# A change to a kernel

A Trainium2 kernel in raw Bass. Each change is traced through the code before it is run; then its result is given, and at the end why.

## The inputs

From the reference program:

~~~python
kernel_name = 'mk_sandwich_d1_jaxref_r4_ac2704'
_drawn_inputs = setup_inputs
def setup_inputs(seed: int=0):
    np.random.seed(seed)
    _w = jnp.asarray
    def _L0_attn_setup():
        import jax, jax.numpy as jnp
        import numpy as np
        DIM = 256
        HEADS = 16
        EPS = 1e-12
        key = jax.random.key(seed)
        ks = jax.random.split(key, 6)
        b, n, dim, h = (2, 512, DIM, HEADS)
        x = jax.random.normal(ks[0], (b, n, dim), dtype=jnp.float32)
        w_qkv = jax.random.normal(ks[1], (3 * dim, dim), dtype=jnp.float32) / np.sqrt(dim)
        w_out = jax.random.normal(ks[2], (dim, dim), dtype=jnp.float32) / np.sqrt(dim)
        b_out = jax.random.normal(ks[3], (dim,), dtype=jnp.float32) * 0.02
        norm_g = jnp.ones((1, h, 1, 1), dtype=jnp.float32)
        norm_b = jnp.zeros((1, h, 1, 1), dtype=jnp.float32)
        return {'x': x, 'w_qkv': w_qkv, 'w_out': w_out, 'b_out': b_out, 'norm_g': norm_g, 'norm_b': norm_b}
    _L0_attn_in = _L0_attn_setup()
    def _L0_ffn_setup():
        import jax, jax.numpy as jnp
        import numpy as np
        B, SEQ, DIM = (2, 1024, 256)
        E, S = (8, 128)
        HID = 4 * DIM
        SCALE = DIM ** 0.5
        def rmsnorm(x, gamma):
            n = jnp.linalg.norm(x, axis=-1, keepdims=True)
            return x / jnp.maximum(n, 1e-12) * SCALE * gamma
        key = jax.random.key(seed)
        ks = jax.random.split(key, 4)
        w_init = lambda k, shape: jax.random.normal(k, shape, dtype=jnp.float32) * 0.02
        return {'x': jax.random.normal(ks[0], (B, SEQ, DIM), dtype=jnp.float32), 'norm_gamma': jnp.ones((DIM,), jnp.float32), 'slot_norm_gamma': jnp.ones((DIM,), jnp.float32), 'slot_embeds': jax.random.normal(ks[1], (E, S, DIM), dtype=jnp.float32), 'w1': w_init(ks[2], (E, DIM, HID)), 'b1': jnp.zeros((E, HID), jnp.float32), 'w2': w_init(ks[3], (E, HID, DIM)), 'b2': jnp.zeros((E, DIM), jnp.float32)}
    _L0_ffn_in = _L0_ffn_setup()
    _d = {'L0_attn_x': _L0_attn_in['x'], 'L0_attn_w_qkv': _L0_attn_in['w_qkv'], 'L0_attn_w_out': _L0_attn_in['w_out'], 'L0_attn_b_out': _L0_attn_in['b_out'], 'L0_attn_norm_g': _L0_attn_in['norm_g'], 'L0_attn_norm_b': _L0_attn_in['norm_b'], 'L0_ffn_norm_gamma': _L0_ffn_in['norm_gamma'], 'L0_ffn_slot_norm_gamma': _L0_ffn_in['slot_norm_gamma'], 'L0_ffn_slot_embeds': _L0_ffn_in['slot_embeds'], 'L0_ffn_w1': _L0_ffn_in['w1'], 'L0_ffn_b1': _L0_ffn_in['b1'], 'L0_ffn_w2': _L0_ffn_in['w2'], 'L0_ffn_b2': _L0_ffn_in['b2']}
    _x0 = _d['L0_attn_x']
    _d['L0_attn_x'] = jax.random.normal(jax.random.fold_in(jax.random.key(seed), 1), (8, 512, 256), dtype=_x0.dtype)
    del _x0
    return _d
def setup_inputs(seed=0):
    import zlib
    import numpy as np
    out = dict(_drawn_inputs(seed))
    spreads = {'L0_attn_norm_g': (1.0, 0.2),
     'L0_attn_norm_b': (0.0, 0.1),
     'L0_ffn_norm_gamma': (1.0, 0.2),
     'L0_ffn_slot_norm_gamma': (1.0, 0.2),
     'L0_ffn_b1': (0.0, 0.1),
     'L0_ffn_b2': (0.0, 0.1)}
    factors = {'L0_attn_b_out': 4.533}
    for name, (base, spread) in spreads.items():
        noise = np.random.default_rng([zlib.crc32(name.encode()), seed]).standard_normal(out[name].shape)
        drawn = base * np.exp(spread * noise) if base else spread * noise
        out[name] = jnp.asarray(drawn.astype(out[name].dtype))
    for name, factor in factors.items():
        out[name] = (out[name] * factor).astype(out[name].dtype)
    return out
~~~

## The kernel

This version passes the check below. Parts that the changes do not touch are left out, as marked.

~~~python
from contextlib import ExitStack
import concourse.bass as bass
from concourse import mybir
from concourse.bass import ds
F32 = mybir.dt.float32
F32R = mybir.dt.float32r
ALU = mybir.AluOpType
ACT = mybir.ActivationFunctionType
AX = mybir.AxisListType
def attention_then_soft_moe(nc, x, wqkv_t, wout_t, bout, norm_g, norm_b, gamma, slot_gamma,
                            slots_in, w1, b1, w2, b2, identity, head_mask, head_pick, out):
    P = 128
    B, N, D = x.shape
    E, _, HID = w1.shape
    S = slots_in.shape[1]
    NT = N // P
    KD = D // P
    KH = HID // P
    HALVES = 2
    EH = E // HALVES
    BH = B // HALVES
    HALF = BH * S
    DZ = D + 2
    HPT = head_pick.shape[1]
    RING = 4
    XRING = 4
    LN_EPS = 1e-5
    NORM_EPS = 1e-12
    ROOT_D = float(D) ** 0.5
    PASSES = [(0, 0), (0, 1), (1, 0)]
    assert S == P and N == 512 and D == 256 and B == 8 and E == 8 and HALF == 512
    x2_dram = nc.dram_tensor("x2_scratch", [B, N, D], F32, kind="Internal").ap()
    comb_dram = nc.dram_tensor("combine_scratch", [B, E, P, N], F32, kind="Internal").ap()
    def token_tiles(ap):
        return ap.rearrange("b (t p) d -> p (b t) d", p=P)
# ... lines 36 to 39 left out
    with ExitStack() as ctx:
        def sem(name):
            return ctx.enter_context(nc.semaphore(name))
        def sb_in(scope):
            return lambda name, shape, dt=F32: scope.enter_context(nc.sbuf_tensor(name, shape, dt))
# ... lines 45 to 100 left out
        with ExitStack() as scope:
# ... lines 102 to 112 left out
            disp = sb("disp", [P, RING, N])
            disp_r = sb("disp_r", [P, 2, HALVES, NT, EH * S], F32R)
            run_min = sb("run_min", [P, N])
            tok_min = sb("tok_min", [P, NT])
# ... lines 117 to 125 left out
        with ExitStack() as scope:
# ... lines 127 to 129 left out
            comb_r = sb("comb_r", [P, RING, 2, N], F32R)
            eo_r = sb("eo_r", [P, 2, 2, E, DZ], F32R)
            x2_d = sb("x2_d", [P, 2, NT, D])
            mix = sb("mix", [P, 2, NT, D])
# ... lines 134 to 137 left out
        bank = [ctx.enter_context(nc.psum_tensor(f"bank{i}", [P, 512], F32)) for i in range(8)]
# ... lines 139 to 179 left out
        qT_ready = sem("qT_ready")
        gq_in_psum = sem("gq_in_psum")
        qGq_ready = sem("qGq_ready")
        o_in_psum = sem("o_in_psum")
        norm_in_psum = sem("norm_in_psum")
        norm_clamped = sem("norm_clamped")
        norm_rooted = sem("norm_rooted")
        norm_inverted = sem("norm_inverted")
        o_scaled = sem("o_scaled")
        oT_in_psum = sem("oT_in_psum")
        oT_hi = sem("oT_hi")
        oT_split = sem("oT_split")
        proj_in_psum = sem("proj_in_psum")
        proj_ready = sem("proj_ready")
        p_stats = sem("p_stats")
        p_aggr = sem("p_aggr")
        p_std = sem("p_std")
        p_rstd = sem("p_rstd")
        p_normed = sem("p_normed")
        x2_ready = sem("x2_ready")
        x2_stats = sem("x2_stats")
        x2_aggr = sem("x2_aggr")
        x2_kept = sem("x2_kept")
        y_rooted = sem("y_rooted")
        y_step = sem("y_step")
        y_scaled = sem("y_scaled")
        y_ready = sem("y_ready")
        y_hi = sem("y_hi")
        y_split = sem("y_split")
        yT_in_psum = sem("yT_in_psum")
        yT_hi = sem("yT_hi")
        yT_ready = sem("yT_ready")
        logits_in_psum = sem("logits_in_psum")
        logits_kept = sem("logits_kept")
        disp_exp = sem("disp_exp")
        disp_inv = sem("disp_inv")
        disp_normed = sem("disp_normed")
        dispT_in_psum = sem("dispT_in_psum")
        disp_hi = sem("disp_hi")
        disp_split = sem("disp_split")
        slots_in_psum = sem("slots_in_psum")
        slots_ready = sem("slots_ready")
        run_min_step = sem("run_min_step")
        min_in_psum = sem("min_in_psum")
        tok_min_ready = sem("tok_min_ready")
        diag_ready = sem("diag_ready")
        shift_in_psum = sem("shift_in_psum")
        comb_shifted = sem("comb_shifted")
        comb_exp = sem("comb_exp")
        w_hi = sem("w_hi")
        w_split = sem("w_split")
        sl_hi = sem("sl_hi")
        sl_split = sem("sl_split")
        h_in_psum = sem("h_in_psum")
        h_act = sem("h_act")
        h_hi = sem("h_hi")
        h_split = sem("h_split")
        eo_steps = sem("eo_steps")
        eo_ready = sem("eo_ready")
        eo_padded = sem("eo_padded")
        eor_hi = sem("eor_hi")
        eor_split = [sem(f"eor_split{h}") for h in range(HALVES)]
        comb_hi = sem("comb_hi")
        comb_split = sem("comb_split")
        comb_used = sem("comb_used")
        z_inv = sem("z_inv")
        mix_ready = sem("mix_ready")
        m_stats = sem("m_stats")
        m_aggr = sem("m_aggr")
        m_std = sem("m_std")
        m_rstd = sem("m_rstd")
        m_normed = sem("m_normed")
        out_ready = sem("out_ready")
        N_CONSTS = 9
        N_WEIGHTS = 2
        PAIRS = B // 2
        def attention_finished(eng):
            eng.wait_ge(x2_kept, B)
            eng.wait_ge(x2_stored, 16 * B)
            eng.wait_ge(snT_ready, KD * HALVES)
        def weights_finished(eng):
            eng.wait_ge(slots_ready, B * HALVES * KD)
            eng.wait_ge(comb_exp, B * E)
            for r in range(RING):
                eng.wait_ge(comb_stored[r], 16 * B * E // RING)
        def experts_finished(eng):
            eng.wait_ge(eo_steps, E * HALVES * KH)
            eng.wait_ge(eo_ready, E * HALVES)
        def alone(eng):
            eng.nop(nofuse=True)
        def x_rows(b, t, n):
            return xin[:, ds((b % XRING) * NT + t, n), :]
        def eo_rows(b):
            return slots_eo[:].rearrange("p (e f) n -> p e (f n)", f=HALVES)[:, :, ds(b * D, D)]
        def rest_of_eo(eng, b, u, h):
            eng.wait_ge(eor_hi, b + 1)
            if not (isinstance(b, int) and b < 2):
                eng.wait_ge(comb_used, (b - 1) * E)
            alone(eng)
            es = slice(h * EH, (h + 1) * EH)
            eng.tensor_tensor(eo_r[:, u, 1, es, 0:D], eo_rows(b)[:, es], eo_r[:, u, 0, es, 0:D].bitcast(F32),
                              ALU.subtract).then_inc(eor_split[h], 1)
        def y_of(b):
            return y[:, ds(b % 2, 1)].rearrange("p a t d -> p (a t) d")
        block = ctx.enter_context(nc.Block())
        @block.sync
        def _(sp):
            def load_x(b):
                sp.dma_start(xin[:, ds((b % XRING) * NT, NT), :], x_v[:, ds(b * NT, NT), :]).then_inc(x_loaded, 16)
            load_x(0)
            sp.dma_start(ident[:], identity).then_inc(ident_loaded, 16)
            sp.dma_start(wqkvT[:], wqkv_t.rearrange("(k p) o -> p k o", p=P)).then_inc(weights_loaded, 16)
            sp.wait_ge(x_loaded, 16)
            load_x(1)
            sp.dma_start(woutT[:], wout_t.rearrange("(k p) o -> p k o", p=P)).then_inc(weights_loaded, 16)
            sp.dma_start(mask[:], head_mask).then_inc(consts_loaded, 16)
            sp.dma_start(head_sel[:], head_pick).then_inc(consts_loaded, 16)
            sp.dma_start(g_col[:], norm_g).then_inc(consts_loaded, 16)
            sp.dma_start(b_col[:], norm_b).then_inc(consts_loaded, 16)
            sp.dma_start(bout_bc[:], bout.to_broadcast([P, D])).then_inc(consts_loaded, 16)
            sp.dma_start(gam[:], gamma).then_inc(consts_loaded, 16)
            sp.dma_start(sgam[:], slot_gamma).then_inc(consts_loaded, 16)
            sp.dma_start(se, slots_in.rearrange("e s d -> s e d")).then_inc(se_loaded, 16)
            sp.dma_start(b1_sb[:], b1).then_inc(consts_loaded, 16)
            sp.dma_start(b2_bc[:], b2.to_broadcast([P, E, D])).then_inc(consts_loaded, 16)
            def store_x2(b):
                sp.wait_ge(x2_ready, b + 1)
                sp.dma_start(x2_v[:, ds(b * NT, NT), :], proj[:]).then_inc(x2_stored, 16)
            for b in (2, 3):
                sp.wait_ge(x_loaded, 16 * b)
                load_x(b)
            with sp.Fori(4, B) as b:
                sp.wait_ge(x_loaded, 16 * b)
                alone(sp)
                store_x2(b - 4)
                load_x(b)
            with sp.Fori(B - 4, B) as b:
                store_x2(b)
            attention_finished(sp)
            def load_weights(e):
                sp.dma_start(w1_raw, w1_v[:, ds(e * KD, KD), :]).then_inc(w_loaded, 16)
                sp.dma_start(w2_raw, w2_v[:, ds(e * KH, KH), :]).then_inc(w_loaded, 16)
            def load_x2(b):
                sp.dma_start(x2[:], x2_v[:, ds(b * NT, NT), :]).then_inc(x2_loaded, 16)
            def store_combine(b, m):
                sp.wait_ge(comb_exp, b * E + m + 1)
                sp.dma_start(comb_v[:, ds(b * E + m, 1), :], comb[:, m % RING:m % RING + 1, :])\
                    .then_inc(comb_stored[m % RING], 16)
            load_x2(0)
            sp.wait_ge(y_ready, 1)
            load_x2(1)
            load_weights(0)
            with sp.Fori(1, B - 1) as b:
                sp.wait_ge(y_ready, b + 1)
                load_x2(b + 1)
                for m in range(E):
                    store_combine(b - 1, m)
            for b in (B - 2, B - 1):
                for m in range(E):
                    store_combine(b, m)
            weights_finished(sp)
            with sp.Fori(1, E) as e:
                sp.wait_ge(w_split, 2 * e)
                load_weights(e)
            sp.wait_ge(w_split, 2 * E)
            def load_combine(b, u):
                sp.dma_start(comb_in[u], comb_v[:, ds(b * E, E), :]).then_inc(comb_loaded[u], 16)
            def load_residual(b, u):
                sp.dma_start(x2_d[:, u], x2_v[:, ds(b * NT, NT), :]).then_inc(x2d_loaded[u], 16)
            def store_out(b, u):
                sp.wait_ge(out_ready, b + 1)
                sp.dma_start(out_v[:, ds(b * NT, NT), :], mix[:, u]).then_inc(out_stored[u], 16)
            load_combine(0, 0)
            experts_finished(sp)
            load_combine(1, 1)
            for u in range(2):
                load_residual(u, u)
            def next_combine(b, u):
                sp.wait_ge(comb_split, (b + 1) * E)
                load_combine(b + 2, u)
            def store_and_reload(b, u):
                store_out(b, u)
                load_residual(b + 2, u)
            next_combine(0, 0)
            next_combine(1, 1)
            store_and_reload(0, 0)
            with sp.Fori(1, PAIRS - 1) as it:
                for u in range(2):
                    next_combine(2 * it + u, u)
                    store_and_reload(2 * it + u - 1, 1 - u)
            store_and_reload(B - 3, 1)
# ... lines 371 to 378 left out
        def _(pool):
            def add_x(b):
                pool.wait_ge(p_normed, b + 1)
                alone(pool)
                nc.gpsimd.tensor_tensor(proj[:], proj[:], x_rows(b, 0, NT), ALU.add).then_inc(x2_ready, 1)
# ... lines 384 to 386 left out
            def normalise_dispatch(b, m):
                pool.wait_ge(disp_inv, b * E + m + 1)
                alone(pool)
                nc.gpsimd.tensor_scalar(disp[:, m % RING, :], disp[:, m % RING, :], rz_disp[:, m:m + 1], 1.0,
                                        ALU.mult, ALU.mult).then_inc(disp_normed, 1)
            def rest_of_y(b, k):
                pool.wait_ge(y_hi, b * KD + k + 1)
                alone(pool)
                cols = slice(k * P, (k + 1) * P)
                nc.gpsimd.tensor_tensor(y_r[:, 1, :, cols], y_of(b)[:, :, cols], y_r[:, 0, :, cols].bitcast(F32),
                                        ALU.subtract).then_inc(y_split, 1)
            def weights_of(b):
                for m in range(E):
                    if m in (4, 6):
                        rest_of_y(b, m // 2 - 2)
                    normalise_dispatch(b, m)
# ... lines 403 to 406 left out
            def add_residual(b, u):
                pool.wait_ge(x2d_loaded[u], 16 * (b // 2 + 1))
                pool.wait_ge(m_normed, b + 1)
                alone(pool)
                nc.gpsimd.tensor_tensor(mix[:, u], mix[:, u], x2_d[:, u], ALU.add).then_inc(out_ready, 1)
# ... lines 412 to 419 left out
        def _(pe):
            pe.wait_ge(ident_loaded, 16)
            def transpose_xn(b, first):
                pe.wait_ge(xn_ready, b + 1)
                if not first:
                    pe.wait_ge(cw_ready, b)
                for k in range(KD):
                    for t in range(NT):
                        last = pe.transpose(bank[k][:, t * P:(t + 1) * P], xn[:, t, k * P:(k + 1) * P], ident[:])
                    last.then_inc(xnT_in_psum, 1)
# ... lines 430 to 464 left out
            def queries(b):
                pe.wait_ge(xnT_split, b + 1)
                pe.wait_ge(attn_w_split, 1)
                steps = [(k, i, j) for k in range(KD) for i, j in PASSES]
                for h in range(KD):
                    for n, (k, i, j) in enumerate(steps):
                        last = pe.matmul(bank[h][:, :], wqkv_r[:, i, k, h * P:(h + 1) * P], xnT_r[:, j, k, :],
                                         start=(n == 0), stop=(n == len(steps) - 1))
                    last.then_inc(qT_in_psum, 1)
            def gram_times_q(b, first):
                pe.wait_ge(heads_ready, b + 1)
                if first:
                    pe.wait_ge(snT_ready, KD * HALVES)
                else:
                    pe.wait_ge(oT_split, b)
                for h in range(KD):
                    last = pe.matmul(bank[4 + h][:, :], heads[:, h, 0, :], qT[:, h, :], start=True, stop=True)
                last.then_inc(gq_in_psum, 1)
            def outputs(b, first):
                if not first:
                    pe.wait_ge(proj_ready, b)
                for t in range(NT):
                    for h in range(KD):
                        at = (t % 2) * D + h * P
                        last = pe.matmul(bank[6 + t // 2][:, at:at + P], qT[:, h, t * P:(t + 1) * P],
                                         heads[:, h, 1, :], start=True, stop=True)
                last.then_inc(o_in_psum, 1)
            def norms(b):
                pe.wait_ge(qGq_ready, b + 1)
                for t in range(NT):
                    for h in range(KD):
                        at = (t * KD + h) * HPT
                        last = pe.matmul(bank[3][:, at:at + HPT], qGq[:, h, t * P:(t + 1) * P], head_sel[:],
                                         start=True, stop=True)
                last.then_inc(norm_in_psum, 1)
            def transpose_o(b):
                pe.wait_ge(o_scaled, b + 1)
                for h in range(KD):
                    for t in range(NT):
                        last = pe.transpose(bank[4 + h][:, t * P:(t + 1) * P], o_tok[:, t, h * P:(h + 1) * P], ident[:])
                    last.then_inc(oT_in_psum, 1)
            def projection(b):
                pe.wait_ge(oT_split, b + 1)
                steps = [(h, i, j) for h in range(KD) for i, j in PASSES]
                for t in range(NT):
                    for n, (h, i, j) in enumerate(steps):
                        last = pe.matmul(bank[6 + t // 2][:, (t % 2) * D:(t % 2 + 1) * D],
                                         oT_r[:, i, h, t * P:(t + 1) * P], wout_r[:, j, h, :],
                                         start=(n == 0), stop=(n == len(steps) - 1))
                last.then_inc(proj_in_psum, 1)
            def transpose_slots():
                for h in range(HALVES):
                    pe.wait_ge(se_normed, h + 1)
                    for k in range(KD):
                        for e in range(EH):
                            last = pe.transpose(bank[4 + 2 * h + k][:, e * S:(e + 1) * S],
                                                se[:, h * EH + e, k * P:(k + 1) * P], ident[:])
                        last.then_inc(seT_in_psum, 1)
            def attention(b, front=True, back=True, first_back=False):
# ... lines 524 to 568 left out
            def transpose_dispatch(b, m, first=False):
                pe.wait_ge(disp_normed, b * E + m + 1)
                if m >= 2 or not first:
                    pe.wait_ge(disp_split, b * E + m - 1)
                for t in range(NT):
                    last = pe.transpose(bank[2 + m % 2][:, t * S:(t + 1) * S], disp[:, m % RING, t * P:(t + 1) * P],
                                        ident[:])
                last.then_inc(dispT_in_psum, 1)
            fill_steps = [(t, i, j) for t in range(NT) for i, j in PASSES]
            def fill_slots(b, h, k, part, first=False):
                if part == 0:
                    pe.wait_ge(disp_split, b * E + (h + 1) * EH)
                    pe.wait_ge(y_split, b * KD + k + 1)
                    if h > 0 or not first:
# ... lines 583 to 590 left out
            def transpose_min(b, last=False):
                pe.wait_ge(run_min_step, (b + 1) * (E - 1))
                if not last:
                    pe.wait_ge(yT_ready, (b + 1) * KD + 1)
                for t in range(NT):
                    done = pe.transpose(bank[6][:, t * P:(t + 1) * P], run_min[:, t * P:(t + 1) * P], ident[:])
                done.then_inc(min_in_psum, 1)
            def spread_shift(b, last=False):
                pe.wait_ge(diag_ready, (b + 1) * NT)
                if last:
                    pe.wait_ge(comb_shifted, b * E)
                else:
                    pe.wait_ge(yT_ready, (b + 2) * KD)
                pe.matmul(bank[7][:, :], ones_r[:], diag[:].rearrange("p t n -> p (t n)"), start=True, stop=True)\
                    .then_inc(shift_in_psum, 1)
            def leftover(b, m, first=False, last=False):
                if m == 0:
                    transpose_min(b, last)
                if m < 2:
                    transpose_dispatch(b, E - 2 + m, first)
                if m < 6:
                    h, k = divmod(m // 2 + 1, KD)
                    fill_slots(b, h, k, m % 2, first)
                if m == 0:
                    spread_shift(b, last)
# ... lines 616 to 662 left out
            def expert(e, q, first=False):
                for i in range(HALVES * KH):
                    hidden(e, q, i, first)
                    if i >= 2:
                        expert_out(e, q, i - 2, first)
                    elif not first:
                        expert_out(e - 1, 1 - q, HALVES * KH - 2 + i)
# ... lines 670 to 677 left out
            def combine(b, u):
                if not (isinstance(b, int) and b < 2):
                    pe.wait_ge(mix_ready, b - 1)
                for m in range(E):
                    if m % EH == 0:
                        pe.wait_ge(eor_split[m // EH], b + 1)
                    pe.wait_ge(comb_split, b * E + m + 1)
                    for t in range(NT):
                        for n, (i, j) in enumerate(PASSES):
                            last = pe.matmul(bank[4 * u + t][:, 0:DZ], comb_r[:, m % RING, i, t * P:(t + 1) * P],
                                             eo_r[:, u, j, m, :], start=(m == 0 and n == 0),
                                             stop=(m == E - 1 and n == 2))
                    last.then_inc(comb_used, 1)
# ... lines 691 to 697 left out
        def _(sc):
            act_fn = nc.scalar.activation
            def norm_slots():
                sc.wait_ge(se_loaded, 16)
                for e in range(E):
                    if e:
                        sc.wait_ge(se_squared, e)
                    act_fn(se_sq[:], se[:, e, :], ACT.Square, bias=zero_col[:], accum_out=se_sum[:, e:e + 1])\
                        .then_inc(se_squared, 1)
                sc.wait_ge(se_squared, E)
                act_fn(se_scale[:], se_sum[:], ACT.Sqrt, bias=zero_col[:]).then_inc(se_rooted, 1)
            def round_slots():
                sc.wait_ge(se_step, 3)
                for h in range(HALVES):
                    for k in range(KD):
                        sc.wait_ge(seT_in_psum, h * KD + k + 1)
                        act_fn(snT[:, 0, k, h * EH * S:(h + 1) * EH * S], bank[4 + 2 * h + k][:, :], ACT.Copy,
                               scale=both_gam[:, k:k + 1]).then_inc(snT_hi, 1)
            def root_x(b):
                sc.wait_ge(x_aggr, b + 1)
                act_fn(rstd[:], mv[:, :, 1], ACT.Sqrt, bias=eps_ln[:]).then_inc(x_std, 1)
            def round_xn(b, first=False):
                sc.wait_ge(xn_ready, b + 1)
                if not first:
                    sc.wait_ge(gram_in_psum, b)
                act_fn(xn_r[:, 0], xn[:], ACT.Copy).then_inc(xn_hi, 1)
            def round_xnT(b, first):
                if not first:
                    sc.wait_ge(qT_in_psum, b * KD)
                    sc.wait_ge(sums_in_psum, b)
                for k in range(KD):
                    sc.wait_ge(xnT_in_psum, b * KD + k + 1)
                    act_fn(xnT_r[:, 0, k, :], bank[k][:, :], ACT.Identity, bias=zero_col[:],
                           accum_out=xsum[:, k:k + 1]).then_inc(xnT_hi, 1)
            def round_gram(b, first):
                sc.wait_ge(gram_in_psum, b + 1)
                if not first:
                    sc.wait_ge(cw_in_psum, b * KD)
                act_fn(gram_r[:, 0], bank[2][:, :].rearrange("p (k d) -> p k d", k=KD), ACT.Copy)\
                    .then_inc(gram_hi, 1)
            def keep_cw(b, first):
                if not first:
                    sc.wait_ge(heads_in_psum, b)
                for k in range(KD):
                    sc.wait_ge(cw_in_psum, b * KD + k + 1)
                    last = act_fn(cw[:, k, :], bank[k][:, :], ACT.Copy)
                last.then_inc(cw_ready, 1)
            def keep_qT(b, first):
                if not first:
                    sc.wait_ge(o_in_psum, b)
                    sc.wait_ge(qGq_ready, b)
                for h in range(KD):
                    sc.wait_ge(qT_in_psum, b * KD + h + 1)
                    act_fn(qT[:, h, :], bank[h][:, :], ACT.Copy).then_inc(qT_ready, 1)
            def root_norm(b):
                sc.wait_ge(norm_clamped, b + 1)
                act_fn(nrm[:], nrm[:], ACT.Sqrt, bias=zero_col[:]).then_inc(norm_rooted, 1)
            def round_oT(b, first):
                if not first:
                    sc.wait_ge(proj_in_psum, b)
                for h in range(KD):
                    sc.wait_ge(oT_in_psum, b * KD + h + 1)
                    alone(sc)
                    act_fn(oT_r[:, 0, h, :], bank[4 + h][:, :], ACT.Identity, bias=vb[:, ds(b % 2, 1), h:h + 1]
                           .rearrange("p a c -> p (a c)")).then_inc(oT_hi, 1)
            def root_proj(b):
                sc.wait_ge(p_aggr, b + 1)
                act_fn(rstd2[:], mv2[:, :, 1], ACT.Sqrt, bias=eps_ln[:]).then_inc(p_std, 1)
# ... lines 766 to 786 left out
            sc.wait_ge(weights_loaded, 16 * N_WEIGHTS)
            act_fn(wqkv_r[:, 0], wqkvT[:], ACT.Copy)
            act_fn(wout_r[:, 0], woutT[:], ACT.Copy).then_inc(attn_w_hi, 1)
            attention(0, back=False, end=False)
            norm_slots()
# ... lines 792 to 801 left out
            def round_yT(b, first=False):
                for k in range(KD):
                    sc.wait_ge(yT_in_psum, b * KD + k + 1)
                    if k == 0 and not first:
                        sc.wait_ge(logits_in_psum, b * E)
                    act_fn(yT_r[:, 0, k, :], bank[6 + k][:, :], ACT.Copy).then_inc(yT_hi, 1)
            def round_y(b, k, first=False):
                if k == 0:
                    sc.wait_ge(y_ready, b + 1)
                if not first:
                    sc.wait_ge(slots_in_psum, (b * HALVES - 1) * KD + k + 1)
                cols = slice(k * P, (k + 1) * P)
                act_fn(y_r[:, 0, :, cols], y_of(b)[:, :, cols], ACT.Copy).then_inc(y_hi, 1)
            def exp_dispatch(b, m, first):
                sc.wait_ge(logits_kept, b * E + m + 1)
                if m >= RING or not first:
                    sc.wait_ge(dispT_in_psum, b * E + m - RING + 1)
                act_fn(disp[:, m % RING, :], neg_lt[:, m, :], ACT.Exp, bias=neg_max[:, m:m + 1], scale=-1.0,
                       accum_out=z_disp[:, m:m + 1]).then_inc(disp_exp, 1)
            def round_dispatch(b, m, first):
                sc.wait_ge(dispT_in_psum, b * E + m + 1)
                h = m // EH
                if m % EH == 0 and not first:
                    sc.wait_ge(slots_in_psum, ((b - 1) * HALVES + h + 1) * KD)
                act_fn(disp_r[:, 0, h, :, (m % EH) * S:(m % EH + 1) * S],
                       bank[2 + m % 2][:, :].rearrange("p (t s) -> p t s", t=NT), ACT.Copy).then_inc(disp_hi, 1)
            def keep_slots(b, h, k):
                sc.wait_ge(slots_in_psum, (b * HALVES + h) * KD + k + 1)
                alone(sc)
                dst = slots_eo[:, h * EH * HALVES:(h + 1) * EH * HALVES, :].rearrange("p (e f) n -> p e (f n)", f=HALVES)
                at = b * S + b // BH * (KD * HALF - BH * S) + k * HALF
                act_fn(dst[:, :, ds(at, S)], bank[4 + k][:, :].rearrange("p (e s) -> p e s", e=EH), ACT.Copy,
                       scale=gam[:, k:k + 1]).then_inc(slots_ready, 1)
            def exp_combine(b, m):
                sc.wait_ge(comb_shifted, b * E + m + 1)
                act_fn(comb[:, m % RING, :], comb[:, m % RING, :], ACT.Exp, bias=zero_col[:], scale=-1.0)\
                    .then_inc(comb_exp, 1)
            def weights_of(b, first=False, second=False, last=False):
                for m in range(E):
                    if m % 2 == 0 and not first:
                        h, k = divmod(m // 2, KD)
                        keep_slots(b - 1, h, k)
                    if m in (4, 6):
                        round_y(b, m // 2 - 2, first)
                    if m == E - 1 and not last:
                        round_yT(b + 1)
                    if m < 2 and not first:
                        round_dispatch(b - 1, E - 2 + m, second)
                    exp_dispatch(b, m, first)
                    if m >= 2:
                        round_dispatch(b, m - 2, first)
                    if not first:
                        exp_combine(b - 1, m)
            round_yT(0, first=True)
            weights_of(0, first=True)
            weights_of(1, second=True)
            with sc.Fori(2, B - 1) as b:
                weights_of(b)
            weights_of(B - 1, last=True)
            for m in range(E):
                if m % 2 == 0:
                    keep_slots(B - 1, *divmod(m // 2, KD))
                if m < 2:
                    round_dispatch(B - 1, E - 2 + m, False)
                exp_combine(B - 1, m)
            weights_finished(sc)
            def round_weights(e, q):
                sc.wait_ge(w_loaded, 32 * (e + 1))
                act_fn(w1_r[:, q, 0], w1_raw, ACT.Copy).then_inc(w_hi, 1)
                act_fn(w2_r[:, q, 0], w2_raw, ACT.Copy).then_inc(w_hi, 1)
            def activate(e, i, first):
                n = e * HALVES * KH + i
                sc.wait_ge(h_in_psum, n + 1)
                if i >= 2 or not first:
                    sc.wait_ge(h_split, n - 1)
                alone(sc)
                act_fn(act[:, i % 2, :], bank[i % RING][:, :], ACT.Gelu, bias=b1_sb[:, ds(e * KH + i % KH, 1)])\
                    .then_inc(h_act, 1)
                sc.wait_ge(h_act, n + 1)
                if i >= RING or not first:
                    sc.wait_ge(eo_steps, n - RING + 1)
                act_fn(act_r[:, i % RING, 0, :], act[:, i % 2, :], ACT.Copy).then_inc(h_hi, 1)
            def expert(e, q, first=False, last=False):
                for i in range(HALVES * KH):
                    activate(e, i, first)
                    if i == 6 and not last:
                        if not first:
                            sc.wait_ge(eo_steps, e * HALVES * KH)
                        round_weights(e + 1, 1 - q)
            round_weights(0, 0)
            expert(0, 0, first=True)
            with sc.Fori(0, E // 2 - 1) as it:
                expert(2 * it + 1, 1)
                expert(2 * it + 2, 0)
            expert(E - 1, 1, last=True)
            experts_finished(sc)
            def round_combine(b, u, m, first=False):
                if m == 0:
                    sc.wait_ge(comb_loaded[u], 16 * (b // 2 + 1))
                if m >= RING or not first:
                    sc.wait_ge(comb_used, b * E + m - RING + 1)
                act_fn(comb_r[:, m % RING, 0, :], comb_in[u][:, m, :], ACT.Copy).then_inc(comb_hi, 1)
            def round_eo(b, u):
                if not (isinstance(b, int) and b < 2):
                    sc.wait_ge(comb_used, (b - 1) * E)
                act_fn(eo_r[:, u, 0, :, 0:D], eo_rows(b), ACT.Copy).then_inc(eor_hi, 1)
            def keep_mix(b, u):
                sc.wait_ge(z_inv, b + 1)
                if not (isinstance(b, int) and b < 2):
                    sc.wait_ge(out_stored[u], 16 * (b // 2))
                for t in range(NT):
                    last = act_fn(mix[:, u, t, :], bank[4 * u + t][:, 0:D], ACT.Copy, scale=rz_d[:, u, t:t + 1])
                last.then_inc(mix_ready, 1)
            def root_mix(b, u):
                sc.wait_ge(m_aggr, b + 1)
                act_fn(rstd_d[:, u, :], mv_d[:, u, :, 1], ACT.Sqrt, bias=eps_ln[:]).then_inc(m_std, 1)
            def combine(b, u, first=False, last=False):
                for m in range(E):
                    if m == 5 and not last:
                        round_eo(b + 1, 1 - u)
                    round_combine(b, u, m, first)
                    if m == 2 and not first:
                        keep_mix(b - 1, 1 - u)
                    if m == 5 and not first:
                        root_mix(b - 1, 1 - u)
            combine(0, 0, first=True)
            combine(1, 1)
            combine(2, 0)
            with sc.Fori(1, PAIRS - 1) as it:
                combine(2 * it + 1, 1)
                combine(2 * it + 2, 0)
            combine(B - 1, 1, last=True)
            keep_mix(B - 1, 1)
            root_mix(B - 1, 1)
        @block.vector
        def _(dve):
            v = nc.vector
            v.memset(eps_ln[:], LN_EPS)
            v.memset(zero_col[:], 0.0)
            v.memset(ones_f[:], 1.0).then_inc(se_step, 1)
            dve.wait_ge(se_step, 1)
            v.tensor_copy(ones_r[:], ones_f[:]).then_inc(consts_set, 1)
            def scale_slots():
                dve.wait_ge(consts_loaded, 16 * N_CONSTS)
                v.tensor_tensor(both_gam[:], gam[:], sgam[:], ALU.mult).then_inc(se_step, 1)
                dve.wait_ge(se_rooted, 1)
                v.tensor_scalar(se_scale[:], se_scale[:], NORM_EPS, 1.0 / ROOT_D, ALU.max, ALU.mult)\
                    .then_inc(se_step, 1)
                dve.wait_ge(se_step, 3)
                v.reciprocal(se_scale[:], se_scale[:]).then_inc(se_step, 1)
                dve.wait_ge(se_step, 4)
                for h in range(HALVES):
                    for e in range(h * EH, (h + 1) * EH):
                        last = v.tensor_scalar(se[:, e, :], se[:, e, :], se_scale[:, e:e + 1], None, ALU.mult)
                    last.then_inc(se_normed, 1)
            def rest_of_slots():
                for h in range(HALVES):
                    for k in range(KD):
                        dve.wait_ge(snT_hi, h * KD + k + 1)
                        cols = slice(h * EH * S, (h + 1) * EH * S)
                        v.scalar_tensor_tensor(out=snT[:, 1, k, cols], in0=bank[4 + 2 * h + k][:, :],
                                               scalar=both_gam[:, k:k + 1], in1=snT[:, 0, k, cols].bitcast(F32),
                                               op0=ALU.mult, op1=ALU.subtract).then_inc(snT_ready, 1)
            def stats_of_x(b):
                dve.wait_ge(x_loaded, 16 * (b + 1))
                for t in range(NT):
                    last = v.bn_stats(st[:, t, :], x_rows(b, t, 1))
                last.then_inc(x_stats, 1)
                dve.wait_ge(x_stats, b + 1)
                alone(dve)
                for t in range(NT):
                    last = v.bn_aggr(mv[:, t, :], st[:, t, :])
                last.then_inc(x_aggr, 1)
            def invert_x_std(b):
                dve.wait_ge(x_std, b + 1)
                v.reciprocal(rstd[:], rstd[:]).then_inc(x_rstd, 1)
            def norm_x(b, first=False):
                dve.wait_ge(x_rstd, b + 1)
                if not first:
                    dve.wait_ge(xnT_in_psum, b * KD)
                    dve.wait_ge(xn_split, b)
                for t in range(NT):
                    last = v.tensor_scalar(xn[:, t:t + 1, :], x_rows(b, t, 1), mv[:, t, 0:1], rstd[:, t:t + 1],
                                           ALU.subtract, ALU.mult)
                last.then_inc(xn_ready, 1)
            def rest_of_xn(b):
                dve.wait_ge(xn_hi, b + 1)
                v.tensor_tensor(xn_r[:, 1], xn[:], xn_r[:, 0].bitcast(F32), ALU.subtract).then_inc(xn_split, 1)
            def rest_of_xnT(b):
                for k in range(KD):
                    dve.wait_ge(xnT_hi, b * KD + k + 1)
                    last = v.tensor_tensor(xnT_r[:, 1, k, :], bank[k][:, :], xnT_r[:, 0, k, :].bitcast(F32),
                                           ALU.subtract)
                last.then_inc(xnT_split, 1)
            def rest_of_gram(b):
                dve.wait_ge(gram_hi, b + 1)
                v.tensor_tensor(gram_r[:, 1], bank[2][:, :].rearrange("p (k d) -> p k d", k=KD),
                                gram_r[:, 0].bitcast(F32), ALU.subtract).then_inc(gram_split, 1)
            def keep_heads(b, first):
                dve.wait_ge(heads_in_psum, b + 1)
                if not first:
                    dve.wait_ge(o_in_psum, b)
                for h in range(KD):
                    v.tensor_tensor(heads[:, h, 0, :], bank[2][:, h * D:h * D + P], mask[:], ALU.mult)
                    v.scalar_tensor_tensor(out=heads[:, h, 1, :], in0=bank[2][:, h * D + P:(h + 1) * D],
                                           scalar=g_col[:, h:h + 1], in1=mask[:], op0=ALU.mult, op1=ALU.mult)
                dve.wait_ge(sums_in_psum, b + 1)
                v.tensor_tensor(vb[:, ds(b % 2, 1), :].rearrange("p a c -> p (a c)"), bank[3][:, 0:KD], b_col[:],
                                ALU.mult).then_inc(heads_ready, 1)
            def times_q(b):
                dve.wait_ge(gq_in_psum, b + 1)
                for h in range(KD):
                    last = v.tensor_tensor(qGq[:, h, :], bank[4 + h][:, :], qT[:, h, :], ALU.mult)
                last.then_inc(qGq_ready, 1)
            def clamp_norm(b):
                dve.wait_ge(norm_in_psum, b + 1)
                v.tensor_scalar(nrm[:], bank[3][:, 0:NT * KD * HPT], NORM_EPS * NORM_EPS, None, ALU.max)\
                    .then_inc(norm_clamped, 1)
            def scale_o(b):
                dve.wait_ge(norm_rooted, b + 1)
                v.reciprocal(nrm[:], nrm[:]).then_inc(norm_inverted, 1)
# ... lines 1023 to 1031 left out
            def rest_of_oT(b):
                for h in range(KD):
                    dve.wait_ge(oT_hi, b * KD + h + 1)
                    alone(dve)
                    last = v.scalar_tensor_tensor(out=oT_r[:, 1, h, :], in0=bank[4 + h][:, :],
                                                  scalar=vb[:, ds(b % 2, 1), h:h + 1].rearrange("p a c -> p (a c)"),
                                                  in1=oT_r[:, 0, h, :].bitcast(F32),
                                                  op0=ALU.add, op1=ALU.subtract)
                last.then_inc(oT_split, 1)
# ... lines 1041 to 1060 left out
            def norm_proj(b):
                dve.wait_ge(p_std, b + 1)
                v.reciprocal(rstd2[:], rstd2[:]).then_inc(p_rstd, 1)
                dve.wait_ge(p_rstd, b + 1)
                for t in range(NT):
                    last = v.tensor_scalar(proj[:, t, :], proj[:, t, :], mv2[:, t, 0:1], rstd2[:, t:t + 1],
                                           ALU.subtract, ALU.mult)
                last.then_inc(p_normed, 1)
# ... lines 1069 to 1152 left out
            def rest_of_yT(b, k):
                dve.wait_ge(yT_hi, b * KD + k + 1)
                v.tensor_tensor(yT_r[:, 1, k, :], bank[6 + k][:, :], yT_r[:, 0, k, :].bitcast(F32),
                                ALU.subtract).then_inc(yT_ready, 1)
            def keep_logits(b, m, first):
                dve.wait_ge(logits_in_psum, b * E + m + 1)
                if not first:
                    dve.wait_ge(disp_exp, (b - 1) * E + m + 1)
                    dve.wait_ge(comb_shifted, (b - 1) * E + m + 1)
                    dve.wait_ge(run_min_step, b * (E - 1))
                v.tensor_scalar(neg_lt[:, m, :], bank[m % 2][:, :], -1.0, None, ALU.mult, ALU.min,
                                accum_out=neg_max[:, m:m + 1]).then_inc(logits_kept, 1)
# ... lines 1165 to 1175 left out
            def shift_combine(b, m, first=False):
                if m == 0:
                    dve.wait_ge(shift_in_psum, b + 1)
                if m >= RING or not first:
                    dve.wait_ge(comb_stored[m % RING], 16 * (b * (E // RING) + m // RING))
                v.tensor_tensor(comb[:, m % RING, :], neg_lt[:, m, :], bank[7][:, :], ALU.subtract)\
                    .then_inc(comb_shifted, 1)
            def invert_sum(b, m):
                dve.wait_ge(disp_exp, b * E + m + 1)
                v.reciprocal(rz_disp[:, m:m + 1], z_disp[:, m:m + 1]).then_inc(disp_inv, 1)
            def rest_of_dispatch(b, m):
                dve.wait_ge(disp_hi, b * E + m + 1)
                h, cols = m // EH, slice((m % EH) * S, (m % EH + 1) * S)
                v.tensor_tensor(disp_r[:, 1, h, :, cols], bank[2 + m % 2][:, :].rearrange("p (t s) -> p t s", t=NT),
                                disp_r[:, 0, h, :, cols].bitcast(F32), ALU.subtract).then_inc(disp_split, 1)
# ... lines 1191 to 1233 left out
            for m in range(2):
                shift_combine(B - 1, m)
                rest_of_dispatch(B - 1, E - 2 + m)
            for m in range(2, E):
                shift_combine(B - 1, m)
            weights_finished(dve)
            def rest_of_weights(e, q):
                for n, (raw, parts) in enumerate(((w1_raw, w1_r), (w2_raw, w2_r))):
                    dve.wait_ge(w_hi, 2 * e + n + 1)
                    v.tensor_tensor(parts[:, q, 1], raw, parts[:, q, 0].bitcast(F32), ALU.subtract)\
                        .then_inc(w_split, 1)
            def split_slots(e, f, first=False):
                n = e * HALVES + f + 1
                if not first:
                    dve.wait_ge(h_in_psum, e * HALVES * KH - (HALVES - 1 - f) * KH)
                src = slots_eo[:, ds(e * HALVES + f, 1), :].rearrange("p a (k n) -> p (a k) n", k=KD)
                v.tensor_copy(sl_r[:, f, 0], src).then_inc(sl_hi, 1)
                dve.wait_ge(sl_hi, n)
                v.tensor_tensor(sl_r[:, f, 1], src, sl_r[:, f, 0].bitcast(F32), ALU.subtract).then_inc(sl_split, 1)
            def rest_of_act(e, i):
                n = e * HALVES * KH + i
                dve.wait_ge(h_hi, n + 1)
                v.tensor_tensor(act_r[:, i % RING, 1, :], act[:, i % 2, :], act_r[:, i % RING, 0, :].bitcast(F32),
                                ALU.subtract).then_inc(h_split, 1)
            def keep_eo(e, f):
                dve.wait_ge(eo_steps, (e * HALVES + f + 1) * KH)
                for c in range(BH // 2):
                    last = v.tensor_tensor(slots_eo[:, ds(e * HALVES + f, 1), c * 2 * D:(c + 1) * 2 * D]
                                           .rearrange("p a (c d) -> p (a c) d", d=D),
                                           bank[4 + 2 * f + c][:, :].rearrange("p (c d) -> p c d", d=D),
                                           b2_bc[:, ds(e, 1), :].to_broadcast([P, 2, D]), ALU.add)
                last.then_inc(eo_ready, 1)
            def expert(e, q, first=False, last=False):
                split_slots(e, 1, first)
                for i in range(HALVES * KH):
                    rest_of_act(e, i)
                    if i == 2 and not first:
                        keep_eo(e - 1, 1)
                    if i == KH + 2:
                        keep_eo(e, 0)
                    if i == 7 and not last:
                        rest_of_weights(e + 1, 1 - q)
                    if i == KH + 3 and not last:
                        split_slots(e + 1, 0)
            split_slots(0, 0, first=True)
            rest_of_weights(0, 0)
            expert(0, 0, first=True)
            with dve.Fori(0, E // 2 - 1) as it:
                expert(2 * it + 1, 1)
                expert(2 * it + 2, 0)
            expert(E - 1, 1, last=True)
            keep_eo(E - 1, 1)
            experts_finished(dve)
            for u in range(2):
                v.memset(eo_r[:, u, 0, :, D:D + 1].bitcast(F32), 1.0)
                v.memset(eo_r[:, u, 0, :, D + 1:DZ].bitcast(F32), 0.0)
                v.memset(eo_r[:, u, 1, :, D:DZ].bitcast(F32), 0.0).then_inc(eo_padded, 1)
            def rest_of_combine(b, u, m):
                dve.wait_ge(comb_hi, b * E + m + 1)
                v.tensor_tensor(comb_r[:, m % RING, 1, :], comb_in[u][:, m, :], comb_r[:, m % RING, 0, :].bitcast(F32),
                                ALU.subtract).then_inc(comb_split, 1)
            def invert_z(b, u):
                dve.wait_ge(comb_used, (b + 1) * E)
                for t in range(NT):
                    last = v.reciprocal(rz_d[:, u, t:t + 1], bank[4 * u + t][:, D:D + 1])
                last.then_inc(z_inv, 1)
            def stats_of_mix(b, u):
                dve.wait_ge(mix_ready, b + 1)
                for t in range(NT):
                    last = v.bn_stats(st_d[:, u, t, :], mix[:, u, t, :])
                last.then_inc(m_stats, 1)
                dve.wait_ge(m_stats, b + 1)
                alone(dve)
                for t in range(NT):
                    last = v.bn_aggr(mv_d[:, u, t, :], st_d[:, u, t, :])
                last.then_inc(m_aggr, 1)
            def norm_mix(b, u):
                dve.wait_ge(m_std, b + 1)
                v.reciprocal(rstd_d[:, u, :], rstd_d[:, u, :]).then_inc(m_rstd, 1)
                dve.wait_ge(m_rstd, b + 1)
                for t in range(NT):
                    last = v.tensor_scalar(mix[:, u, t, :], mix[:, u, t, :], mv_d[:, u, t, 0:1],
                                           rstd_d[:, u, t:t + 1], ALU.subtract, ALU.mult)
                last.then_inc(m_normed, 1)
            def combine(b, u, first=False, last=False):
                for m in range(E):
                    rest_of_combine(b, u, m)
                    if m == 1 and not first:
                        invert_z(b - 1, 1 - u)
                    if m == 4 and not first:
                        stats_of_mix(b - 1, 1 - u)
                    if m == 6 and not last:
                        rest_of_eo(dve, b + 1, 1 - u, 0)
                    if m == 7 and not first:
                        norm_mix(b - 1, 1 - u)
            v.tensor_copy(eo_r[:, 0, 0, :, 0:D], eo_rows(0)).then_inc(eor_hi, 1)
            for h in range(HALVES):
                rest_of_eo(dve, 0, 0, h)
            combine(0, 0, first=True)
            with dve.Fori(0, PAIRS - 1) as it:
                combine(2 * it + 1, 1)
                combine(2 * it + 2, 0)
            combine(B - 1, 1, last=True)
            for step in (invert_z, stats_of_mix, norm_mix):
                step(B - 1, 1)
def kernel(L0_attn_x, L0_attn_w_qkv, L0_attn_w_out, L0_attn_b_out, L0_attn_norm_g, L0_attn_norm_b,
           L0_ffn_norm_gamma, L0_ffn_slot_norm_gamma, L0_ffn_slot_embeds, L0_ffn_w1, L0_ffn_b1, L0_ffn_w2,
           L0_ffn_b2):
    import numpy as np
    import concourse.bacc as bacc
    from concourse.bass_utils import run_bass_kernel_spmd
    P = 128
    x = np.asarray(L0_attn_x)
    D = x.shape[2]
    heads = np.asarray(L0_attn_norm_g).size
    per_head = D // heads
    def by_row(a, rows):
        return np.ascontiguousarray(np.asarray(a).reshape(rows, P).T)
    head_of = np.arange(P) // per_head
    arrays = {
        "x": np.ascontiguousarray(x),
        "wqkv_t": np.ascontiguousarray(np.asarray(L0_attn_w_qkv).T),
        "wout_t": np.ascontiguousarray(np.asarray(L0_attn_w_out).T),
        "bout": np.ascontiguousarray(np.asarray(L0_attn_b_out).reshape(1, D)),
        "norm_g": by_row(np.repeat(np.asarray(L0_attn_norm_g).ravel(), per_head), D // P),
        "norm_b": by_row(np.repeat(np.asarray(L0_attn_norm_b).ravel(), per_head), D // P),
        "gamma": by_row(L0_ffn_norm_gamma, D // P),
        "slot_gamma": by_row(L0_ffn_slot_norm_gamma, D // P),
        "slots_in": np.ascontiguousarray(np.asarray(L0_ffn_slot_embeds)),
        "w1": np.ascontiguousarray(np.asarray(L0_ffn_w1)),
        "b1": by_row(L0_ffn_b1, np.asarray(L0_ffn_b1).size // P),
        "w2": np.ascontiguousarray(np.asarray(L0_ffn_w2)),
        "b2": np.ascontiguousarray(np.asarray(L0_ffn_b2)[None]),
        "identity": np.eye(P, dtype=np.float32),
        "head_pick": (head_of[:, None] == np.arange(P // per_head)[None, :]).astype(np.float32),
        "head_mask": (head_of[:, None] == head_of[None, :]).astype(np.float32),
    }
    nc = bacc.Bacc("TRN2", target_bir_lowering=False, num_devices=1)
    args = {k: nc.dram_tensor(f"in_{k}", a.shape, mybir.dt.from_np(a.dtype), kind="ExternalInput").ap()
            for k, a in arrays.items()}
    out = nc.dram_tensor("out_0", x.shape, F32, kind="ExternalOutput").ap()
    attention_then_soft_moe(nc, **args, out=out)
    r = run_bass_kernel_spmd(nc, [{f"in_{k}": a for k, a in arrays.items()}], core_ids=[0])
    return r.results[0]["out_0"]
~~~

## The check

Each version is built for the chip and then run in the instruction-level simulator with its race detector on. The run must end, and the outputs must be finite and agree with the reference within bounds. A version can fail by a data race, a semaphore race, a deadlock, NaN or inf, wrong values, a read of memory that it has not written, or a refusal by the build. The simulator fills memory that was never written with NaN and refuses most reads of bytes that still belong to an earlier tile.

## Change 1, to the kernel above

~~~diff
--- before.py
+++ after.py
@@ -272,7 +272,7 @@
         def eo_rows(b):
             return slots_eo[:].rearrange("p (e f) n -> p e (f n)", f=HALVES)[:, :, ds(b * D, D)]
         def rest_of_eo(eng, b, u, h):
-            eng.wait_ge(eor_hi, b + 1)
+            eng.wait_ge(eor_hi, b * HALVES + h + 1)
             if not (isinstance(b, int) and b < 2):
                 eng.wait_ge(comb_used, (b - 1) * E)
             alone(eng)
@@ -901,10 +901,11 @@
                 if m >= RING or not first:
                     sc.wait_ge(comb_used, b * E + m - RING + 1)
                 act_fn(comb_r[:, m % RING, 0, :], comb_in[u][:, m, :], ACT.Copy).then_inc(comb_hi, 1)
-            def round_eo(b, u):
+            def round_eo(b, u, h):
                 if not (isinstance(b, int) and b < 2):
                     sc.wait_ge(comb_used, (b - 1) * E)
-                act_fn(eo_r[:, u, 0, :, 0:D], eo_rows(b), ACT.Copy).then_inc(eor_hi, 1)
+                es = slice(h * EH, (h + 1) * EH)
+                act_fn(eo_r[:, u, 0, es, 0:D], eo_rows(b)[:, es], ACT.Copy).then_inc(eor_hi, 1)
             def keep_mix(b, u):
                 sc.wait_ge(z_inv, b + 1)
                 if not (isinstance(b, int) and b < 2):
@@ -917,8 +918,8 @@
                 act_fn(rstd_d[:, u, :], mv_d[:, u, :, 1], ACT.Sqrt, bias=eps_ln[:]).then_inc(m_std, 1)
             def combine(b, u, first=False, last=False):
                 for m in range(E):
-                    if m == 5 and not last:
-                        round_eo(b + 1, 1 - u)
+                    if m in (4, 6) and not last:
+                        round_eo(b + 1, 1 - u, m // 2 - 2)
                     round_combine(b, u, m, first)
                     if m == 2 and not first:
                         keep_mix(b - 1, 1 - u)
@@ -1326,8 +1327,9 @@
                         rest_of_eo(dve, b + 1, 1 - u, 0)
                     if m == 7 and not first:
                         norm_mix(b - 1, 1 - u)
-            v.tensor_copy(eo_r[:, 0, 0, :, 0:D], eo_rows(0)).then_inc(eor_hi, 1)
             for h in range(HALVES):
+                es = slice(h * EH, (h + 1) * EH)
+                v.tensor_copy(eo_r[:, 0, 0, es, 0:D], eo_rows(0)[:, es]).then_inc(eor_hi, 1)
                 rest_of_eo(dve, 0, 0, h)
             combine(0, 0, first=True)
             with dve.Fori(0, PAIRS - 1) as it:
~~~

### Trace

1. The diff, hunk by hunk.
 - `rest_of_eo`: the threshold on `eor_hi` goes from `b + 1` to `b * HALVES + h + 1`.
 - `round_eo`: gains `h` and writes `eo_r[:, u, 0, es, 0:D]` for four experts. It reads `eo_rows(b)[:, es]` and increments `eor_hi` once per half.
 - ScalarE `combine`: `round_eo` is called at m = 4 and m = 6 with h = 0 and 1, instead of once at m = 5. Both calls stand before that trip's `round_combine`.
 - DVE start-up: one `tensor_copy` over 8 experts becomes two over 4, each incrementing `eor_hi` and each followed by `rest_of_eo(dve, 0, 0, h)`.

2. Shapes. With E = 8 and EH = 4, `es` is 0:4 or 4:8, and each operand is [128, 4, 256]. For h = 0, 1 the two slices cover 0:8 with no gap. `eo_rows(b)[:, es]` is the same view that `rest_of_eo` already takes. All operands are in SBUF, with fp32 read and F32R written, on VectorE and ScalarE, which the Trainium skill lists as SBUF readers and writers. No allocation grows. Columns D:DZ remain with the memsets, which write other addresses.

3. Intended count of `eor_hi`. Batch 0 gives 1 and 2 from DVE. Batch 1 gives 3 and 4 from ScalarE in `combine(0, 0, first=True)`. Batch 2 gives 5 and 6, and batch 7 ends at 15 and 16. The thresholds are b*2+1 and b*2+2: 1 and 2 for b = 0, 3 and 4 for b = 1, 15 and 16 for b = 7. The totals agree, provided the increments arrive in that order. Two engines increment this semaphore, so the order needs proof.

4. Can ScalarE's first increment come before DVE's? In `combine(0, 0, first=True)` ScalarE runs m = 0..3 through `round_combine(0, 0, m, True)`. At m = 0 it waits `comb_loaded[0]` >= 16. The wait `if m >= RING or not first` is false for m = 0, 1, 2, 3, since RING = 4 and first is true. Each trip only writes its own slot `comb_r[:, m, 0, :]`. `keep_mix` and `root_mix` are skipped because first is true.

5. At m = 4 the new code calls `round_eo(1, 1, 0)` before `round_combine(0, 0, 4, True)`. In it `b` is the int 1, so `isinstance(b, int) and b < 2` suppresses the `comb_used` wait. The ACTIVATE then runs and increments `eor_hi`. Its only gates are `experts_finished` (`eo_steps`, `eo_ready`), the load of `comb_in[0]` and ScalarE's own queue. None of these depends on the new DVE copies, because `experts_finished` on DVE stands in front of those copies.

6. What ordered this earlier? Previously the call stood at m = 5, after `round_combine(0, 0, 4, True)`, whose `sc.wait_ge(comb_used, b * E + m - RING + 1)` is comb_used >= 1. PE increments `comb_used` after `eor_split[0]` >= 1 and `comb_split` >= 1. DVE issues `rest_of_combine(0, 0, 0)` after both start-up `rest_of_eo` calls, so DVE had by then passed its `eor_hi` waits. The earlier position at m = 4 precedes that wait and loses this chain.

7. DVE side. After the memsets: copy h = 0 (increment), wait `eor_hi` >= 1, subtract; copy h = 1 (increment), wait `eor_hi` >= 2, subtract. If ScalarE's batch 1 increment lands while copy h = 0 is in flight, the value 1 comes from ScalarE and the first wait passes too early. Equally, DVE's first increment plus ScalarE's gives 2, and the second wait passes while copy h = 1 is in flight.
 The order on the DVE queue does not repair this: the Trainium skill's VectorE page states that its DRAIN does not make a same-engine read after write safe without a semaphore. So `eo_r[:, 0, 0, es]` could also be read before it is written.

8. Timing is no ordering either. ScalarE has four 512-column copies and then a 1024-column one before its increment; DVE has six small memsets and four passes of 1024 columns. These are comparable spans, so on the nominal schedule the increment may fall near the second wait. Whatever the schedule, no happens-before edge joins ScalarE's increment to DVE's waits for 1 and 2.

9. Is the m = 6 call also loose? By then ScalarE has passed `comb_used` >= 1 and >= 2 in trips 4 and 5. By the chain of step 6, DVE is then past both start-up waits. This one is ordered.

10. Later batches. `round_eo(2, 0, 0)` in `combine(1, 1)` waits `comb_used` >= 8. That needs `comb_split` = 8, issued by DVE at m = 7 of `combine(0)`, after DVE's `rest_of_eo(dve, 1, 1, 0)` at m = 6 passed its wait for 3. From batch 1 on only ScalarE increments, so count and queue order agree. In the middle trip with b = 4, `round_eo(5, 1, 0)` waits `comb_used` >= 32, so all of batches 0..3 have been consumed and `eo_r[:, 1]` is free. The last call is `round_eo(7, 1, h)` in `combine(6, 0)`; `combine(7, 1, last=True)` makes none.

11. Deadlock? DVE's wait for 3 at m = 6 needs ScalarE's m = 4, which needs nothing from DVE's m = 6. The h = 1 wait for 4 needs ScalarE's m = 6, which needs `comb_used` >= 2 and hence DVE splits 0 and 1 only. No cycle appears. The caller of `rest_of_eo` with h = 1 for b >= 1 lies in the lines left out, and the finding does not depend on it.

12. Weighing. One fault stands: ScalarE's increment of `eor_hi` for batch 1 is unordered with DVE's waits for 1 and 2, so different increments can meet those waits. The premature read of `eo_r` follows from it only on some schedules, while the missing order exists on every one. The forecast is a semaphore race on `eor_hi` at the start of the combine phase.

Verdict before the run: it fails with a semaphore race (chance of passing: 5 in 100).

### Result

The version failed with a semaphore race.

~~~text
SemaphoreRace: DVE (I-7331) waits for semaphore $207 eor_hi >= 1, which can be met by DVE (I-7329) (incremented it to 1) and also by Activation (I-5453) (incremented it to 2): on hardware the wait may pass after either.
~~~

## Trying a fix

Steps 5 to 7 already found this: DVE's wait for `eor_hi` >= 1 (I-7331) should be met by its own copy (I-7329), yet Activation's I-5453, `round_eo(1, 1, 0)` at m = 4, can supply a count. That first call must follow both start-up waits.

~~~diff
--- before.py
+++ after.py
@@ -919,4 +919,6 @@
             def combine(b, u, first=False, last=False):
                 for m in range(E):
+                    if m == 4 and first:
+                        sc.wait_ge(eor_split[HALVES - 1], 1)
                     if m in (4, 6) and not last:
                         round_eo(b + 1, 1 - u, m // 2 - 2)
~~~

`eor_split[1]` reaches 1 only after DVE has passed its waits for 1 and 2, so ScalarE's increments follow both. DVE's start-up needs nothing from ScalarE's m = 4, so no cycle forms. The new risk is the later incrementer of `eor_split[1]`, likely Pool in left-out lines; through `rest_of_eo` it waits for `eor_hi` >= 4 and so follows the new wait. Counts and memory are unchanged, so a pass is likely. Chance of passing: 90 in 100.

The patched version passed the check.

The run confirms that the added wait removes the race; the patched version was not run on a chip. The patch cures the fault and keeps both halves. It gives up ScalarE's freedom to start trip 4 before DVE's start-up subtract ends. "must follow both start-up waits" is too strong: following both DVE increments suffices, so `sc.wait_ge(eor_hi, HALVES)` at the same place would do, untested. Pool as later incrementer was a guess at left-out lines.

## Why change 1 failed

The deciding rule, that a wait must not be open to an increment ordered neither after it nor after the increments it counted, comes from the message and from how such waits are checked. Before the change, `comb_used` >= 1 in trip 4 protected these lines. A chip could be harmed: the Trainium skill says DRAIN does not protect a same-engine read after write. A stale read was not run.

The trace in hindsight. Steps 4 to 7 decided it, and they hold. The first case in step 7, the wait for 1, is the one the message names; its second case, the wait for 2, is not in the message. Step 8's timing estimate stays open beyond what the message shows. Step 11 named the left-out h = 1 caller and did not rest on it; the patched version passed with that caller in place.

To carry over. When a change moves an increment earlier on a semaphore that two engines increment, check that some wait still orders it after every wait meant for the other engine's counts, or after the increments those waits count, especially in the first trips where ring waits are skipped.
